# A change to a kernel

A Trainium2 kernel in raw Bass. Each change is traced through the code before it is run; then its result is given, and at the end why.

## The inputs

The reference program's inputs, by name, type and shape:

~~~text
L0_attn_x: float32 [8, 512, 128]
L0_attn_wq: float32 [128, 128]
L0_attn_bq: float32 [128]
L0_attn_wk: float32 [128, 128]
L0_attn_bk: float32 [128]
L0_attn_wv: float32 [128, 128]
L0_attn_bv: float32 [128]
L0_attn_wc: float32 [128, 128]
L0_attn_bc: float32 [128]
L0_ffn_router_w: float32 [8, 128]
L0_ffn_router_b: float32 [8]
L0_ffn_experts_inter: float32 [7, 128, 512]
L0_ffn_experts_out: float32 [7, 512, 128]
L1_attn_Wq: float32 [128, 128]
L1_attn_bq: float32 [128]
L1_attn_Wk: float32 [128, 128]
L1_attn_bk: float32 [128]
L1_attn_Wv: float32 [128, 128]
L1_attn_bv: float32 [128]
L1_attn_Wo: float32 [128, 128]
L1_attn_bo: float32 [128]
L1_ffn_signatures_raw: float32 [64, 128]
L1_ffn_knot_values: float32 [8]
L1_ffn_temperature: float32 [1]
L1_ffn_compress_w1: float32 [128, 32]
L1_ffn_compress_b1: float32 [32]
L1_ffn_compress_w2: float32 [32, 2]
L1_ffn_compress_b2: float32 [2]
L1_ffn_spline_w1: float32 [64, 2, 16]
L1_ffn_spline_b1: float32 [64, 16]
L1_ffn_spline_w2: float32 [64, 16, 1]
L1_ffn_spline_b2: float32 [64, 1]
L1_ffn_directions: float32 [64, 128]
L1_ffn_norm_gamma: float32 [128]
L1_ffn_norm_beta: float32 [128]
L1_ffn_output_scale: float32 [1]
L2_attn_Wq: float32 [128, 1024]
L2_attn_Wk: float32 [128, 1024]
L2_attn_Wv: float32 [128, 1024]
L2_attn_Wo: float32 [1024, 128]
L2_attn_bo: float32 [128]
L2_ffn_W: float32 [32, 128, 128]
L2_ffn_b: float32 [32, 128]
L2_ffn_ids: int32 [8]
L2_ffn_weights: float32 [8]
L3_attn_Wq: float32 [128, 128]
L3_attn_bq: float32 [128]
L3_attn_Wk: float32 [128, 128]
L3_attn_bk: float32 [128]
L3_attn_Wv: float32 [128, 128]
L3_attn_bv: float32 [128]
L3_ffn_gate_w: float32 [8, 128]
L3_ffn_w_up: float32 [8, 128, 512]
L3_ffn_w_down: float32 [8, 512, 128]
~~~

## The kernel

This version passes the check below. Parts that the changes do not touch are left out, as marked.

~~~python
from collections import namedtuple
from contextlib import ExitStack
import numpy as np
import concourse.bass as bass
import concourse.mybir as mybir
F32 = mybir.dt.float32
BF16 = mybir.dt.bfloat16
I32 = mybir.dt.int32
ALU = mybir.AluOpType
ACT = mybir.ActivationFunctionType
AX = mybir.AxisListType
P = 128
D = 128
B, L = 8, 512
TB = L // P
NT = B * TB
BT = 4
NB = 4
# ... lines 19 to 24 stand in the diff
    def __call__(self, ins):
        ins.then_inc(self.sem, 1)
        self.n += 1
        self.eng.wait_ge(self.sem, self.n)
    def free(self, ins):
        ins.then_inc(self.sem, 1)
        self.n += 1
# ... lines 32 to 35 left out
def semaphores(nc, names):
    for n in names.split():
        if n not in ALL_SEMS.made:
            ALL_SEMS.made[n] = ALL_SEMS.ctx.enter_context(nc.semaphore(n))
    return namedtuple("Semaphores", names)(*[ALL_SEMS.made[n] for n in names.split()])
def clear(nc, s):
    cleared = range(min(h.num for h in s), max(h.num for h in s) + 1)
    assert set(cleared) <= {h.num for h in ALL_SEMS.made.values()}
    nc.all_engine_barrier(sems_to_clear=cleared)
NORM_SEMS = "v_chain g_chain a_chain p_chain var_ready rstd_ready xn_ready xnT_psum xnT_ready "
class Norm:
    def __init__(self, nc, ctx, G, s, tag, psum=None, n=1, own_xb=True):
        sb = lambda name, shape, dt=F32: ctx.enter_context(nc.sbuf_tensor(f"{tag}_{name}", shape, dt))
        self.nc, self.G, self.s = nc, G, s
        self.n, self.tiles = n, n * TB
        self.xb = sb("xb", [P, self.tiles, D]) if own_xb else None
# ... lines 52 to 55 left out
        self.xn = sb("xn", [P, self.tiles, D])
        self.xnT = sb("xnT", [P, n * L])
        self.psum = psum if psum is not None else [
            ctx.enter_context(nc.psum_tensor(f"{tag}_psT{i}", [P, L], F32))[:] for i in range(min(n, 2))]
# ... lines 60 to 69 left out
    def tile_statistics(self, dve, do, src, k=0):
        for t in range(k * TB, k * TB + TB):
            do.free(dve.bn_stats(self.stats[:, t, :], src[:, t, :]))
    def aggregate(self, dve, do, k=0):
        dve.wait_ge(self.s.v_chain, do.n)
        for t in range(k * TB, k * TB + TB):
            do.free(dve.bn_aggr(self.mv[:, t, :], self.stats[:, t, :]))
        dve.wait_ge(self.s.v_chain, do.n)
        here = slice(k * TB, k * TB + TB)
        dve.tensor_scalar(self.ve[:, here], self.mv[:, here, 1], EPS, None, ALU.add).then_inc(self.s.var_ready, 1)
    def scale(self, dve, turn, src, dst, k=0):
        dve.wait_ge(self.s.rstd_ready, turn)
        for t in range(k * TB, k * TB + TB):
            dve.tensor_scalar(dst[:, t, :], src[:, t, :], self.mv[:, t, 0:1], self.rstd[:, t:t + 1],
                              ALU.subtract, ALU.mult).then_inc(self.s.xn_ready, 1)
    def gpsimd(self, pool, turn=1):
        for k in range(self.n):
            pool.wait_ge(self.s.var_ready, turn + k)
            here = slice(k * TB, k * TB + TB)
# ... lines 89 to 104 left out
def setup(nc, ctx, inp):
    sb = lambda n, shape, dt=F32: ctx.enter_context(nc.sbuf_tensor(n, shape, dt))
    G = Shared()
    G.x, G.minus_half = sb("x", [P, NT + TB, D]), sb("minus_half", [P, TB])
    G.ident, G.ident16 = sb("ident", [P, P]), sb("ident16", [P, P], BF16)
    G.WcT, G.bcomb = sb("WcT", [D, D]), sb("bcomb", [P, D])
    G.M, G.gateT = sb("M", [D, KINDS, D]), sb("gateT", [D, KINDS])
    G.route = sb("route", [D, KINDS + NCT + COMP_H])
    G.table = sb("table", [NCT, T_ALL])
    G.knots, G.inv_temp, G.out_scale = sb("knots", [P, KINDS]), sb("inv_temp", [P, 1]), sb("out_scale", [P, 1])
    G.cb1, G.cw2, G.cb2 = sb("cb1", [P, COMP_H]), sb("cw2", [P, 2, COMP_H]), sb("cb2", [P, 2])
    G.half_gamma, G.half_beta, G.desc = sb("half_gamma", [P, D]), sb("half_beta", [P, D]), sb("desc", [P, KINDS])
    with ExitStack() as own:
# ... lines 118 to 124 left out
        with nc.Block() as block:
            @block.sync
            def _(sp):
                load_adapters(sp)
                for q in range(4):
                    sp.dma_start(G.x[:, q * NT // 4:(q + 1) * NT // 4, :],
                                  inp["L0_attn_x"].rearrange("b (t p) d -> p (b t) d", p=P)[
                                      :, q * NT // 4:(q + 1) * NT // 4, :]).then_inc(s.x_loaded, 16)
                load_router(sp)
                sp.wait_ge(s.x_loaded, 64)
                sp.wait_ge(router.router_loaded, 32)
            @block.scalar
            def _(act):
                load_linear(act)
                load_spline(act)
                load_segment(act)
                act.wait_ge(linear.gate_loaded, 16)
                act.wait_ge(segment.seg_loaded, 128)
            @block.gpsimd
            def _(pool):
# ... lines 145 to 148 left out
                pool.affine_select(out=G.ident[:], in_=G.ident[:], compare_op=ALU.not_equal, fill=1.0,
                                   base=0, pattern=[[-1, P]], channel_multiplier=1).then_inc(s.made, 1)
# ... lines 151 to 158 left out
            def _(pe):
                pe.wait_ge(s.made, 1)
                turn_adapters(pe)
                multiply_linear(pe)
            @block.vector
            def _(dve):
                combine_adapters(dve)
                make_signatures(dve)
                copy_linear(dve)
# ... lines 168 to 174 left out
            def _(sp):
                for q in range(4):
                    sp.dma_start(out.rearrange("b (t p) d -> p (b t) d", p=P)[
                        :, q * NT // 4:(q + 1) * NT // 4, :],
                        G.x[:, q * NT // 4:(q + 1) * NT // 4, :]).then_inc(s.stored, 16)
                sp.wait_ge(s.stored, 64)
def adapters_prepare(nc, own, G, inp):
    K = inp["L2_ffn_ids"].shape[0]
    so = lambda n, shape, dt=F32: own.enter_context(nc.sbuf_tensor(n, shape, dt))
# ... lines 184 to 199 left out
        do = Chain(dve, s.sum_chain)
# ... lines 201 to 210 left out
    def turn(pe):
        pe.wait_ge(s.sum_ready, 1)
        pe.transpose(psT[:, 0:D], Wsum[:], G.ident[:]).then_inc(s.sumT_psum, 1)
# ... lines 214 to 217 left out
        N = Norm(nc, ctx, G, s, tag, n=NB)
# ... lines 219 to 235 left out
                def _(pool):
                    N.gpsimd(pool)
                @block.scalar
                def _(act):
                    N.scalar(act)
                @block.tensor
                def _(pe):
                    N.tensor(pe)
                    for k in range(NB):
                        pe.wait_ge(s.xnT_ready, k + 1)
                        if k >= 2:
                            pe.wait_ge(s.y_used, k - 1)
                        for t in range(TB):
                            c = (k * TB + t) * P
                            last = pe.matmul(y[k % 2][:, t, :], N.xnT[:, c:c + P], G.WcT[:], start=True, stop=True)
                        last.then_inc(s.y_ready, 1)
# ... lines 252 to 254 left out
def top2_mask(do, dve, T, probs, mask, n):
    full = [P, n, KINDS, KINDS]
# ... lines 257 to 268 left out
def linear_experts_prepare(nc, own, G, inp):
    up, down = inp["L3_ffn_w_upT"], inp["L3_ffn_w_down"]
    E, I = up.shape[0], up.shape[1]
    C = I // P
# ... lines 273 to 294 left out
def before_table(nc, ctx, G):
    G.before = ctx.enter_context(nc.sbuf_tensor("before", [P, KINDS, KINDS], F32))
    s = semaphores(nc, "before_ones before_made")
    def make(pool):
        pool.memset(G.before[:], 1.0).then_inc(s.before_ones, 1)
        pool.wait_ge(s.before_ones, 1)
        pool.affine_select(out=G.before[:], in_=G.before[:], compare_op=ALU.is_gt, fill=0.0, base=0,
                           pattern=[[1, KINDS], [-1, KINDS]], channel_multiplier=0
# ... lines 303 to 305 left out
def linear_experts_ffn(nc, G, tag):
    E = KINDS
    NY = 3
    with ExitStack() as ctx:
        sb = lambda n, shape, dt=F32: ctx.enter_context(nc.sbuf_tensor(f"{tag}_{n}", shape, dt))
# ... lines 311 to 313 left out
        N = Norm(nc, ctx, G, s, tag, [psT[:]], n=NB)
        y = [ctx.enter_context(nc.psum_tensor(f"{tag}_y{i}", [P, 2, 4, D], F32)) for i in range(NY)]
        logits, probs, mask = sb("logits", [P, WT, E]), sb("probs", [P, WT, E]), sb("mask", [P, WT, E])
        m, r = sb("m", [P, WT]), sb("r", [P, WT])
        acc = sb("acc", [P, WT, D])
        T = RankTiles(eq=sb("eq", [P, WT, E, E])[:], gt=sb("gt", [P, WT, E, E])[:], before=G.before[:])
        with nc.Fori(0, B // NB) as b:
            with nc.Block() as block:
                @block.vector
                def _(dve):
                    do = Chain(dve, s.v_chain)
                    N.vector(dve, do, b)
                    dve.wait_ge(s.logits_psum, NB)
                    do(dve.tensor_copy(logits[:], ps_l[:, 0:WT * E].rearrange("p (t e) -> p t e", e=E)))
                    softmax_rows(do, dve, s.shifted, probs[:], logits[:], m[:], WT)
                    dve.wait_ge(s.exp_ready, 1)
# ... lines 330 to 334 left out
                    def add_expert(t, e):
                        if e == 0:
                            dve.wait_ge(s.y_ready, t + 1)
                        else:
                            dve.wait_ge(s.v_chain, added[t])
# ... lines 340 to 357 left out
                    dve.wait_ge(s.y_used, WT)
# ... lines 359 to 361 left out
                def _(pool):
                    N.gpsimd(pool)
                @block.scalar
                def _(act):
                    N.scalar(act)
                    act.wait_ge(s.shifted, 1)
                    act.activation(probs[:], probs[:], ACT.Exp).then_inc(s.exp_ready, 1)
                @block.tensor
                def _(pe):
                    N.tensor(pe)
                    for k in range(NB):
                        pe.wait_ge(s.xnT_ready, k + 1)
# ... lines 374 to 376 left out
                        last.then_inc(s.logits_psum, 1)
                    for t in range(WT):
                        if t >= NY:
                            pe.wait_ge(s.y_used, t - NY + 1)
                        for h in range(2):
                            last = pe.matmul(y[t % NY][:, h], N.xnT[:, t * P:(t + 1) * P],
                                             G.M[:, 4 * h:4 * h + 4, :], start=True, stop=True)
                        last.then_inc(s.y_ready, 1)
            clear(nc, s)
def capacity_experts_prepare(nc, ctx, G, inp):
# ... lines 387 to 393 stand in the diff
        dma.dma_start(G.router_b[:], row_layout(inp["L0_ffn_router_b"])).then_inc(s.router_loaded, 16)
    def make(pool):
        pool.memset(G.ones[:], 1.0).then_inc(s.ones_set, 1)
# ... lines 397 to 420 stand in the diff
            logits, probs = so("logits", [P, WT, KINDS]), so("probs", [P, WT, KINDS])
            m, r, noop = so("m", [P, WT]), so("r", [P, WT]), so("noop", [P, WT])
            T = RankTiles(eq=so("eq", [P, WT, KINDS, KINDS])[:], gt=so("gt", [P, WT, KINDS, KINDS])[:],
                          before=G.before[:])
            mk, xo = so("mk", [P, WT, KINDS]), so("xo", [P, WT, D])
# ... lines 426 to 431 stand in the diff
                        N.vector(dve, do, b)
                        dve.wait_ge(s.logits_psum, 1)
                        do(dve.tensor_tensor(logits[:], ps_l[:, 0:WT * KINDS].rearrange("p (t e) -> p t e", e=KINDS),
                                             G.router_b[:].unsqueeze(1).to_broadcast([P, WT, KINDS]), ALU.add))
                        softmax_rows(do, dve, s.shifted, probs[:], logits[:], m[:], WT)
                        dve.wait_ge(s.exp_ready, 1)
                        do(dve.tensor_reduce(m[:], probs[:], AX.X, ALU.add))
                        do(dve.reciprocal(r[:], m[:]))
                        do(dve.tensor_tensor(probs[:], probs[:], r[:].unsqueeze(2).to_broadcast([P, WT, KINDS]),
# ... lines 441 to 446 left out
                        do.free(dve.tensor_copy(wts[:, tiles, :], probs[:]))
                        do(dve.tensor_scalar(noop[:], probs[:, :, E], 0.5, None, ALU.mult))
                        for t in range(WT):
                            do.free(dve.scalar_tensor_tensor(out=xo[:, t, :], in0=N.xn[:, t, :], scalar=noop[:, t:t + 1],
                                                             in1=N.xb[:, t, :], op0=ALU.mult, op1=ALU.add))
                        dve.wait_ge(s.v_chain, do.n)
                        do(dve.tensor_copy(G.x[:, tiles, :], xo[:]))
                    @block.gpsimd
                    def _(pool):
                        N.gpsimd(pool)
# ... lines 457 to 464 stand in the diff
                    def _(pe):
                        N.tensor(pe)
                        pe.wait_ge(s.xnT_ready, NB)
                        for t in range(WT):
                            last = pe.matmul(ps_l[:, t * KINDS:(t + 1) * KINDS], N.xnT[:, t * P:(t + 1) * P],
                                             G.routerT[:], start=True, stop=True)
                        last.then_inc(s.logits_psum, 1)
# ... lines 472 to 597 stand in the diff
    G.seg_w = {n: sb(f"seg_{n}", [D, D]) for n in ("wq", "wk", "wv", "wc")}
    G.seg_bq, G.seg_bk = sb("seg_bq", [D, 1]), sb("seg_bk", [D, 1])
    G.seg_bv, G.seg_bc = sb("seg_bv", [P, D]), sb("seg_bc", [P, D])
    G.seg_P = sb("seg_P", [P, SB, TB, P])
    s = semaphores(nc, "seg_loaded seg_cleared")
# ... lines 603 to 613 left out
def segment_attention(nc, G, tag):
    SEG = 32
    NS = L // SEG
    ST = P // SEG
    SCALE = float(np.float32(1.0) / np.sqrt(np.float32(8)))
    with ExitStack() as ctx:
        sb = lambda n, shape, dt=F32: ctx.enter_context(nc.sbuf_tensor(f"{tag}_{n}", shape, dt))
        pb = lambda n: [ctx.enter_context(nc.psum_tensor(f"{tag}_ps_{n}{j}", [P, 512], F32)) for j in range(SB)]
        s = semaphores(nc, NORM_SEMS + "xg_ready q_psum k_psum v_psum vg_psum qk_ready v_ready vg_ready s_psum sg_psum "
                       "shifted exp_ready p_ready pg_ready pgT_psum pgT_ready fused_psum gout_psum fused_ready out_psum")
        q_ps, k_ps, v_ps, g_ps = pb("q"), pb("k"), pb("v"), pb("g")
        N = Norm(nc, ctx, G, s, tag, [x[:] for x in k_ps], n=SB)
        qT, kT, v = sb("qT", [D, SB, L]), sb("kT", [D, SB, L]), sb("v", [P, SB, TB, D])
        xg, vg = sb("xg", [D, SB, NS]), sb("vg", [NS, SB, D])
# ... lines 628 to 633 left out
        batches = range(SB)
        with nc.Fori(0, B // SB) as b:
            with nc.Block() as block:
                @block.vector
                def _(dve):
                    do = Chain(dve, s.v_chain)
                    N.vector(dve, do, b)
                    for j in batches:
                        dve.wait_ge(s.xnT_ready, j + 1)
                        dve.tensor_copy(xg[:, j], N.xnT[:, j * L:(j + 1) * L:SEG]).then_inc(s.xg_ready, 1)
# ... lines 644 to 651 left out
                    for j in batches:
                        dve.wait_ge(s.s_psum, j + 1)
                        S4 = k_ps[j][:].rearrange("p (t k) -> p t k", k=P)
                        for i in range(ST):
                            rows = slice(i * SEG, (i + 1) * SEG)
# ... lines 657 to 666 left out
                    for j in batches:
# ... lines 668 to 672 left out
                        for i in range(ST):
                            rows = slice(i * SEG, (i + 1) * SEG)
# ... lines 675 to 701 left out
                def _(pool):
                    N.gpsimd(pool)
# ... lines 704 to 718 left out
                def _(pe):
                    N.tensor(pe)
                    for j in batches:
                        pe.wait_ge(s.xnT_ready, j + 1)
                        here = slice(j * L, (j + 1) * L)
# ... lines 724 to 763 left out
COMP_H = 32
NCT = KINDS * KINDS
T_W1, T_B1, T_W2, T_B2, T_DIR = 0, 2 * GRID, 3 * GRID, 4 * GRID, 4 * GRID + 1
T_ALL = T_DIR + D
def spline_prepare(nc, own, G, inp):
# ... lines 769 to 785 left out
        for to, of in loads:
            dma.dma_start(to, of).then_inc(s.sp_loaded, 16)
    def make(pool):
        pool.iota(G.desc[:], pattern=[[-1, KINDS]], base=KINDS, channel_multiplier=0,
                  allow_small_or_imprecise_dtypes=True).then_inc(s.desc_made, 1)
        pool.wait_ge(s.desc_made, 1)
    def signatures(dve):
        do = Chain(dve, s.sp_chain)
# ... lines 794 to 813 left out
def spline_ffn(nc, G, tag):
    NR = KINDS + NCT + COMP_H
    with ExitStack() as ctx:
        sb = lambda n, shape, dt=F32: ctx.enter_context(nc.sbuf_tensor(f"{tag}_{n}", shape, dt))
# ... lines 818 to 820 left out
        with ExitStack() as own:
# ... lines 822 to 824 left out
            with nc.Fori(0, B // NB) as b:
                tiles = bass.ds(b * WT, WT)
                with nc.Block() as block:
                    @block.vector
                    def _(dve):
                        do = Chain(dve, s.v_chain)
                        N.vector(dve, do, b)
                        dve.wait_ge(s.xn_ready, WT)
                        do(dve.tensor_copy(xn_all[:, tiles, :], N.xn[:]))
                    @block.gpsimd
                    def _(pool):
                        N.gpsimd(pool)
                    @block.scalar
                    def _(act):
                        N.scalar(act)
                        for k in range(NB):
                            act.wait_ge(s.route_psum, k + 1)
                            act.activation(route[:, bass.ds(b * WT + k * TB, TB), :], r_ps[k % 2][:, :, 0:NR], ACT.Copy
                                           ).then_inc(s.a_chain, 1)
# ... lines 844 to 856 left out
        with ExitStack() as own:
            so = lambda n, shape, dt=F32: own.enter_context(nc.sbuf_tensor(f"{tag}_{n}", shape, dt))
# ... lines 859 to 917 left out
                def _(act):
                    act.wait_ge(s.to_exp, 1)
                    act.activation(sc[:], sc[:], ACT.Exp, scale=-1.0).then_inc(s.exp_ready, 1)
                    act.wait_ge(s.to_exp, 2)
                    act.activation(sc[:], sc[:], ACT.Exp, scale=-1.0).then_inc(s.exp_ready, 1)
                    act.wait_ge(s.pre_gelu, 1)
                    act.activation(h[:], h[:], ACT.Gelu).then_inc(s.gelu_ready, 1)
                    act.wait_ge(s.pre_tanh, 1)
                    act.activation(comp[:], cpre[:], ACT.Tanh).then_inc(s.tanh_ready, 1)
                    act.wait_ge(s.tanh_ready, 1)
# ... lines 928 to 941 left out
                    def _(act):
                        act.activation(ch[:], chosen[:, tiles].rearrange("p t c j -> p t (c j)"), ACT.Copy
                                       ).then_inc(s.chosen_here, 1)
                        for k in range(NB):
                            act.wait_ge(s.chosenT_psum, k + 1)
                            act.activation(chT[:, k], chT_ps[k % 2][:], ACT.Copy).then_inc(s.chosenT_ready, 1)
                            act.wait_ge(s.rows_psum, k + 1)
                            act.activation(rows[:, k * TB:(k + 1) * TB], row_ps[k % 2][:, :, 0:T_ALL], ACT.Copy
                                           ).then_inc(s.rows_ready, 1)
# ... lines 951 to 967 left out
                    def _(pool):
                        N.gpsimd(pool)
# ... lines 970 to 1001 left out
SHIFT = 6 * W8
PRODUCTS = (("h", "h"), ("h", "m"), ("m", "h"), ("h", "l"), ("l", "h"), ("m", "m"))
def narrow_prepare(nc, ctx, G, inp, k):
    sb = lambda n, shape, dt=F32: ctx.enter_context(nc.sbuf_tensor(f"n{k}_{n}", shape, dt))
    R = f"L{k}_attn_"
    scale = float(np.float32(1.0) / np.sqrt(np.float32(W8)))
    G.nw = sb("w", [D, 3 * D])
    G.nb = sb("b", [P, 3 * D])
# ... lines 1010 to 1012 left out
        G.nwo, G.nbo = sb("wo", [D, D]), sb("bo", [P, D])
        G.rope = sb("rope", [P, 2, TB, W8 // 2])
        loads += [(G.nwo[:], inp[R + "Wo"]), (G.nbo[:], row_layout(inp[R + "bo"])), (G.rope[:], inp["rope"])]
    G.lanes = [sb(f"lanes{i}", [P, TB, 2 * H, LANE], BF16) for i in range(2 if k == 1 else 1)]
    G.v_pad = [sb(f"v_pad{i}", [P, TB, H, 32]) for i in range(2)]
# ... lines 1018 to 1021 left out
            def _(sp):
                for to, of in loads:
                    sp.dma_start(to, of).then_inc(s.nw_loaded, 16)
                sp.wait_ge(s.nw_loaded, 16 * len(loads))
            @block.gpsimd
            def _(pool):
                do = Chain(pool, s.lanes_cleared)
                do.free(pool.memset(G.v_pad[0][:], 0.0))
                do(pool.memset(G.v_pad[1][:], 0.0))
                for i in range(2):
                    do(pool.memset(G.v_pad[i][:, :, :, W8], 1.0))
            @block.vector
            def _(dve):
                do = Chain(dve, s.lanes_set)
                for lanes in G.lanes:
                    do(dve.memset(lanes[:], 0.0))
                    do(dve.memset(lanes[:, :, H:, SHIFT:SHIFT + 3], 1.0))
                dve.wait_ge(s.nw_loaded, 16 * len(loads))
                for w in (G.nw, G.nb):
                    do(dve.tensor_scalar(w[:, 0:D], w[:, 0:D], scale, None, ALU.mult))
        clear(nc, s)
def narrow_attention(nc, G, k, tag):
    once = k == 1
    QH = 4
# ... lines 1046 to 1049 left out
    UNITS = PAIRS * PU
    QUADS = PAIRS // 2
    NA, NK = (3, 2) if once else (4, 2)
    NS, NF, NR = 3, 3, 4
# ... lines 1054 to 1060 left out
        sb = lambda n, shape, dt=F32: ctx.enter_context(nc.sbuf_tensor(f"{tag}_{n}", shape, dt))
        pb = lambda n, shape, dt=F32: ctx.enter_context(nc.psum_tensor(f"{tag}_ps_{n}", shape, dt))
# ... lines 1063 to 1074 left out
        N = Norm(nc, ctx, G, s, tag, [ot_flat], own_xb=False)
# ... lines 1076 to 1563 left out
WH = 64
NS = 2
def wide_prepare(nc, ctx, G, inp):
    sb = lambda n, shape, dt=F32: ctx.enter_context(nc.sbuf_tensor(f"w_{n}", shape, dt))
    I = H * WH
    G.ww = {n: sb(n, [D, I]) for n in ("Wq", "Wk", "Wv")}
    G.wwo, G.wbo = sb("wo", [P, I // P, D]), sb("bo", [P, D])
    G.alibi = sb("alibi", [P, H, L])
# ... lines 1572 to 1577 left out
            def _(sp):
                for n, w in G.ww.items():
                    sp.dma_start(w[:], inp["L2_attn_" + n]).then_inc(s.ww_loaded, 16)
                sp.dma_start(G.wwo[:], inp["L2_attn_Wo"].rearrange("(c p) d -> p c d", p=P)).then_inc(s.ww_loaded, 16)
                sp.dma_start(G.wbo[:], row_layout(inp["L2_attn_bo"])).then_inc(s.ww_loaded, 16)
                sp.wait_ge(s.ww_loaded, 80)
            @block.gpsimd
            def _(pool):
                do = Chain(pool, s.distance_ready)
                do(pool.iota(distance[:], pattern=[[-1, L]], base=(TB - 1) * P, channel_multiplier=1,
                             allow_small_or_imprecise_dtypes=True))
                do(pool.affine_select(out=distance[:], in_=distance[:], compare_op=ALU.is_ge, fill=-1e30,
                                      base=(TB - 1) * P, pattern=[[-1, L]], channel_multiplier=1))
            @block.vector
            def _(dve):
                dve.wait_ge(s.distance_ready, 2)
                for h in range(H):
                    dve.tensor_scalar(G.alibi[:, h, :], distance[:], float(slopes[h]), None, ALU.mult
                                      ).then_inc(s.alibi_ready, 1)
                dve.wait_ge(s.alibi_ready, H)
        clear(nc, s)
def wide_attention(nc, G, tag):
# ... lines 1600 to 1604 left out
    UNITS = PAIRS * PU
    NF, NP = 3, 8
    with ExitStack() as ctx:
        sb = lambda n, shape, dt=F32: ctx.enter_context(nc.sbuf_tensor(f"{tag}_{n}", shape, dt))
        pb = lambda n, shape, dt=F32: ctx.enter_context(nc.psum_tensor(f"{tag}_ps_{n}", shape, dt))
# ... lines 1610 to 1616 left out
        N = Norm(nc, ctx, G, s, tag, [misc[:]], own_xb=False)
        spare = [o_ps[0], o_ps[1], acc_ps, st[0], st[1]]
        xnT = [N.xnT, sb("xnT1", [P, L])]
# ... lines 1620 to 1622 left out
        neg_max, total, rec = sb("neg_max", [P, UNITS]), sb("total", [P, UNITS]), sb("rec", [P, UNITS])
# ... lines 1624 to 1849 left out
            def _(pool):
                for j in range(B):
                    N.gpsimd(pool, j + 1)
                    pool.wait_ge(s.rstd_ready, j + 1)
# ... lines 1854 to 1931 left out
        G = setup(nc, ctx, inp)
# ... lines 1933 to 1955 left out
    turned = {"L3_ffn_w_upT": a.pop("L3_ffn_w_up").transpose(0, 2, 1), "L3_ffn_gate_wT": a.pop("L3_ffn_gate_w").T}
# ... lines 1957 to 1980 left out
~~~

## The check

Each version is built for the chip and then run in the instruction-level simulator with its race detector on. The run must end, and the outputs must be finite and agree with the reference within bounds. A version can fail by a data race, a semaphore race, a deadlock, NaN or inf, wrong values, a read of memory that it has not written, or a refusal by the build. The simulator fills memory that was never written with NaN and refuses most reads of bytes that still belong to an earlier tile. The race detector takes semaphore waits and drains, with what follows from them, as order. Queue order serves between TensorE's matmuls and transposes, except in the row-tile case below; on another engine it does not order a compute instruction's write after an earlier compute instruction's read, whatever the distance. It also counts as data races, when nothing orders them, two engines on one PSUM bank and 32-partition quadrant, reads included; two matmuls from different row tiles of one tiling mode into one bank and quadrant; and two Pool instructions in which different Q7 cores both read or both write the same 16 partitions, the cores being counted from each operand's start partition. A wait on an engine's compute instruction covers its earlier compute instructions. Most reads of SBUF or PSUM bytes last written under another tensor's name are refused, padding included.

## Change 1, to the kernel above

~~~diff
--- before.py
+++ after.py
@@ -19,6 +19,8 @@
 WT = NB * TB
 EPS = 1e-5
 KINDS = 8
+CAP = -(-B * L // KINDS)
+SLOT_TILES = CAP // P
 class Chain:
     def __init__(self, eng, sem):
         self.eng, self.sem, self.n = eng, sem, 0
@@ -387,7 +389,6 @@
     sb = lambda n, shape, dt=F32: ctx.enter_context(nc.sbuf_tensor(n, shape, dt))
     G.routerT, G.router_b = sb("routerT", [D, KINDS]), sb("router_b", [P, KINDS])
     G.upto, G.ones = sb("upto", [P, P]), sb("ones", [P, P])
-    G.batch_no = sb("batch_no", [P, NT])
     s = semaphores(nc, "router_loaded ones_set upto_made")
     def load(dma):
         dma.dma_start(G.routerT[:], inp["L0_ffn_router_wT"]).then_inc(s.router_loaded, 16)
@@ -397,24 +398,22 @@
         pool.wait_ge(s.ones_set, 1)
         pool.affine_select(out=G.upto[:], in_=G.ones[:], compare_op=ALU.is_ge, fill=0.0, base=0,
                            pattern=[[1, P]], channel_multiplier=-1).then_inc(s.upto_made, 1)
-        pool.iota(G.batch_no[:], pattern=[[1, B], [0, TB]], base=1, channel_multiplier=0,
-                  allow_small_or_imprecise_dtypes=True).then_inc(s.upto_made, 1)
-        pool.wait_ge(s.upto_made, 2)
+        pool.wait_ge(s.upto_made, 1)
     return s, load, make
 def capacity_experts_ffn(nc, G, inp, tag):
     E = KINDS - 1
     I = inp["L0_ffn_experts_inter"].shape[2]
     C = I // P
-    CAP = -(-B * L // KINDS)
+    Q = SLOT_TILES
+    PARTS = 5
     with ExitStack() as ctx:
         sb = lambda n, shape, dt=F32: ctx.enter_context(nc.sbuf_tensor(f"{tag}_{n}", shape, dt))
-        xnT_all = sb("xnT_all", [D, B * L])
+        dram = lambda n: nc.dram_tensor(f"{tag}_{n}", (B * L + CAP, D), F32, kind="Internal").ap()
+        by_tile = lambda ap: ap.rearrange("(t p) d -> p t d", p=P)
         wts, mask = sb("wts", [P, NT, KINDS]), sb("mask", [P, NT, KINDS])
-        Wi, Wo = sb("Wi", [D, E, I]), sb("Wo", [P, E, C, D])
-        rows_dram = nc.dram_tensor(f"{tag}_combine_rows", (KINDS, B * L), F32, kind="Internal").ap()
-        batches = sb("batches", [1, 1], I32)
+        xn_rows, x_rows = dram("xn_rows"), dram("x_rows")
         with ExitStack() as own:
-            s = semaphores(nc, NORM_SEMS + "logits_psum shifted exp_ready")
+            s = semaphores(nc, NORM_SEMS + "logits_psum shifted exp_ready xn_stored")
             N = Norm(nc, own, G, s, tag, n=NB)
             so = lambda n, shape, dt=F32: own.enter_context(nc.sbuf_tensor(f"{tag}_{n}", shape, dt))
             ps_l = own.enter_context(nc.psum_tensor(tag + "_ps_l", [P, 512], F32))
@@ -426,6 +425,11 @@
             with nc.Fori(0, B // NB) as b:
                 tiles = bass.ds(b * WT, WT)
                 with nc.Block() as block:
+                    @block.sync
+                    def _(sp):
+                        sp.wait_ge(s.xn_ready, WT)
+                        sp.dma_start(by_tile(xn_rows)[:, tiles, :], N.xn[:]).then_inc(s.xn_stored, 16)
+                        sp.wait_ge(s.xn_stored, 16)
                     @block.vector
                     def _(dve):
                         do = Chain(dve, s.v_chain)
@@ -457,8 +461,6 @@
                     @block.scalar
                     def _(act):
                         N.scalar(act)
-                        act.wait_ge(s.xnT_ready, NB)
-                        act.activation(xnT_all[:, bass.ds(b * (NB * L), NB * L)], N.xnT[:], ACT.Copy).then_inc(s.a_chain, 1)
                         act.wait_ge(s.shifted, 1)
                         act.activation(probs[:], probs[:], ACT.Exp).then_inc(s.exp_ready, 1)
                     @block.tensor
@@ -472,126 +474,230 @@
                 clear(nc, s)
         with ExitStack() as own:
             so = lambda n, shape, dt=F32: own.enter_context(nc.sbuf_tensor(f"{tag}_{n}", shape, dt))
-            s = semaphores(nc, "v_chain experts_loaded counts_psum kept_ready rows_psum rows_ready rows_stored")
-            prefix = own.enter_context(nc.psum_tensor(tag + "_ps_prefix", [P, 512], F32))
-            total = own.enter_context(nc.psum_tensor(tag + "_ps_total", [P, 512], F32))
-            rows_ps = own.enter_context(nc.psum_tensor(tag + "_ps_rows", [KINDS, 4, 512], F32))
-            tot, incl, keep = (so(n, [P, NT, KINDS]) for n in ("tot", "incl", "keep"))
-            ones_r, top = so("ones_r", [P, NT]), so("top", [P, 2])
-            rows = so("rows", [KINDS, B * L])
+            pb = lambda n, shape: own.enter_context(nc.psum_tensor(f"{tag}_ps_{n}", shape, F32))
+            s = semaphores(nc, "v_chain counted empty_stored experts_loaded x_stored x_loaded counts_psum told_ready one_hot_ready "
+                               "slots_psum slots_copied index_ready turned xT_ready up_psum hidden_ready "
+                               "out_psum y_ready "
+                               "gathered0_0 gathered0_1 gathered0_2 gathered0_3 gathered1_0 gathered1_1 gathered1_2 gathered1_3 "
+                               "scattered_0 scattered_1 scattered_2 scattered_3")
+            gathered = ((s.gathered0_0, s.gathered0_1, s.gathered0_2, s.gathered0_3),
+                        (s.gathered1_0, s.gathered1_1, s.gathered1_2, s.gathered1_3))
+            scattered = (s.scattered_0, s.scattered_1, s.scattered_2, s.scattered_3)
+            tile_no, token_no, slot_tile, empty_row = (so(n, [P, w]) for n, w in (
+                ("tile_no", NT), ("token_no", 1), ("slot_tile", Q), ("empty_row", Q)))
+            row_no, row16 = so("row_no", [P, P]), so("row16", [P, P], BF16)
+            Wi, Wo = so("Wi", [D, E, I]), so("Wo", [P, E, C, D])
+            tot, incl, kept, weight = (so(n, [P, NT, KINDS]) for n in ("tot", "incl", "kept", "weight"))
+            at_tile, code = so("at_tile", [P, NT, KINDS]), so("code", [P, KINDS, NT], BF16)
+            ones_r, part = so("ones_r", [P, NT]), so("part", [P, 3, NT, KINDS], BF16)
+            here, told = so("here", [P, NT, E, Q], BF16), so("told", [P, NT, E, Q, PARTS], BF16)
+            one_hot = so("one_hot", [P, 2, NT, P], BF16)
+            slots, w_slot = so("slots", [P, 2, Q, PARTS]), so("w_slot", [P, E, Q])
+            row, none, index = so("row", [P, Q]), so("none", [P, Q]), so("index", [P, E, Q], I32)
+            xg, xT = so("xg", [P, 2, Q, D]), so("xT", [D, 2, CAP])
+            hidden, y = so("hidden", [P, 2, C, CAP]), so("y", [P, 2, Q, D])
+            slots_ps, xT_ps = [pb(f"slots{i}", [P, 512]) for i in range(2)], pb("xT", [D, CAP])
+            up, out_ps = pb("up", [P, C, CAP]), pb("out", [P, Q, D])
+            prefix, total = xT_ps, out_ps[:].rearrange("p q d -> p (q d)")
+            slots_of = lambda e: slots_ps[e % 2][:, 0:Q * PARTS]
             with nc.Block() as block:
                 @block.sync
                 def _(sp):
+                    sp.dma_start(by_tile(xn_rows)[:, NT:, :], G.x[:, NT:, :]).then_inc(s.empty_stored, 16)
                     sp.dma_start(Wi[:], inp["L0_ffn_experts_inter"].rearrange("e d i -> d e i")
                                  ).then_inc(s.experts_loaded, 16)
                     sp.dma_start(Wo[:], inp["L0_ffn_experts_out"].rearrange("e (c p) d -> p e c d", p=P)
                                  ).then_inc(s.experts_loaded, 16)
-                    sp.wait_ge(s.experts_loaded, 32)
-                    sp.wait_ge(s.rows_ready, 8)
-                    sp.dma_start(rows_dram, rows[:]).then_inc(s.rows_stored, 16)
-                    sp.wait_ge(s.rows_stored, 16)
+                    sp.dma_start(by_tile(x_rows), G.x[:]).then_inc(s.x_stored, 16)
+                    sp.wait_ge(s.x_stored, 16)
+                    for q in range(Q):
+                        sp.wait_ge(scattered[q], 16 * E)
+                    for i in range(4):
+                        tiles = slice(i * NT // 4, (i + 1) * NT // 4)
+                        sp.dma_start(G.x[:, tiles, :], by_tile(x_rows)[:, tiles, :]).then_inc(s.x_loaded, 16)
+                    sp.wait_ge(s.x_loaded, 64)
                 @block.tensor
                 def _(pe):
+                    def find_slots(e):
+                        pe.wait_ge(s.one_hot_ready, e + 1)
+                        if e == 0:
+                            pe.wait_ge(s.told_ready, 1)
+                        if e >= 2:
+                            pe.wait_ge(s.slots_copied, e - 1)
+                        for t in range(NT):
+                            last = pe.matmul(slots_of(e), one_hot[:, e % 2, t, :],
+                                             told[:, t, e].rearrange("p q c -> p (q c)"), start=(t == 0), stop=(t == NT - 1))
+                        last.then_inc(s.slots_psum, 1)
+                    def turn(e):
+                        if e:
+                            pe.wait_ge(s.xT_ready, e)
+                        for q in range(Q):
+                            pe.wait_ge(gathered[e % 2][q], 16 * (e // 2 + 1))
+                            last = pe.transpose(xT_ps[:, q * P:(q + 1) * P], xg[:, e % 2, q, :], G.ident[:])
+                        last.then_inc(s.turned, 1)
+                    def upward(e):
+                        pe.wait_ge(s.xT_ready, e + 1)
+                        if e == 0:
+                            pe.wait_ge(s.experts_loaded, 32)
+                        for c in range(C):
+                            if e:
+                                pe.wait_ge(s.hidden_ready, (e - 1) * C + c + 1)
+                            pe.matmul(up[:, c, :], Wi[:, e, c * P:(c + 1) * P], xT[:, e % 2, :], start=True, stop=True
+                                      ).then_inc(s.up_psum, 1)
+                    def downward(e):
+                        pe.wait_ge(s.hidden_ready, C * (e + 1))
+                        if e:
+                            pe.wait_ge(s.y_ready, e)
+                        for q in range(Q):
+                            for c in range(C):
+                                last = pe.matmul(out_ps[:, q, :], hidden[:, e % 2, c, q * P:(q + 1) * P],
+                                                 Wo[:, e, c, :], start=(c == 0), stop=(c == C - 1))
+                        last.then_inc(s.out_psum, 1)
                     flat = mask[:].rearrange("p t e -> p (t e)")
                     pe.matmul(prefix[:, 0:NT * KINDS], G.upto[:], flat, start=True, stop=True)
                     pe.matmul(total[:, 0:NT * KINDS], G.ones[:], flat, start=True, stop=True
                               ).then_inc(s.counts_psum, 1)
-                    pe.wait_ge(s.kept_ready, 1)
-                    for g in range(NT // TB):
-                        if g >= 4:
-                            pe.wait_ge(s.rows_ready, g - 3)
-                        for t in range(TB):
-                            last = pe.transpose(rows_ps[:, g % 4, t * P:(t + 1) * P], keep[:, g * TB + t, :], G.ident[:])
-                        last.then_inc(s.rows_psum, 1)
+                    find_slots(0)
+                    find_slots(1)
+                    for e in range(E):
+                        turn(e)
+                        if e:
+                            downward(e - 1)
+                        upward(e)
+                        if e + 2 < E:
+                            find_slots(e + 2)
+                    downward(E - 1)
                 @block.vector
                 def _(dve):
                     do = Chain(dve, s.v_chain)
                     te = lambda ap: ap[:, 0:NT * KINDS].rearrange("p (t e) -> p t e", e=KINDS)
+                    full = [P, NT, E, Q]
+                    def mark_rows(e):
+                        if e >= 2:
+                            dve.wait_ge(s.slots_psum, e - 1)
+                        dve.tensor_tensor(one_hot[:, e % 2], row16[:].unsqueeze(1).to_broadcast([P, NT, P]),
+                                          code[:, e, :].unsqueeze(2).to_broadcast([P, NT, P]), ALU.is_equal
+                                          ).then_inc(s.one_hot_ready, 1)
+                    def read_slots(e):
+                        dve.wait_ge(s.slots_psum, e + 1)
+                        sl = slots[:, e % 2]
+                        do(dve.tensor_copy(sl.rearrange("p q c -> p (q c)"), slots_of(e)))
+                        dve.engine_nop().then_inc(s.slots_copied, 1)
+                        do.free(dve.scalar_tensor_tensor(out=row[:], in0=sl[:, :, 0], scalar=float(P), in1=sl[:, :, 1],
+                                                         op0=ALU.mult, op1=ALU.add))
+                        do(dve.scalar_tensor_tensor(out=none[:], in0=sl[:, :, 0], scalar=0.0, in1=empty_row[:],
+                                                    op0=ALU.is_equal, op1=ALU.mult))
+                        do(dve.scalar_tensor_tensor(out=index[:, e, :], in0=row[:], scalar=float(-P), in1=none[:],
+                                                    op0=ALU.add, op1=ALU.add))
+                        dve.engine_nop().then_inc(s.index_ready, 1)
+                        do(dve.tensor_tensor(w_slot[:, e, :], sl[:, :, 2], sl[:, :, 3], ALU.add))
+                        do.free(dve.tensor_tensor(w_slot[:, e, :], w_slot[:, e, :], sl[:, :, 4], ALU.add))
+                    def weigh(e):
+                        dve.wait_ge(s.v_chain, do.n)
+                        dve.wait_ge(s.out_psum, e + 1)
+                        if e >= 2:
+                            for q in range(Q):
+                                dve.wait_ge(scattered[q], 16 * (e - 1))
+                        dve.tensor_tensor(y[:, e % 2], out_ps[:], w_slot[:, e, :].unsqueeze(2).to_broadcast([P, Q, D]),
+                                          ALU.mult).then_inc(s.y_ready, 1)
                     do(dve.memset(ones_r[:], 1.0))
+                    dve.wait_ge(s.counted, 6)
                     dve.wait_ge(s.counts_psum, 1)
                     do(dve.tensor_copy(tot[:], te(total)))
-                    for e in range(KINDS):
+                    for e in range(E):
                         do.free(dve.tensor_tensor_scan(incl[:, :, e], ones_r[:], tot[:, :, e], 0.0,
                                                        ALU.mult, ALU.add))
+                    do.free(dve.tensor_copy(incl[:, :, E], tot[:, :, E]))
                     dve.wait_ge(s.v_chain, do.n)
                     do(dve.tensor_tensor(incl[:], incl[:], tot[:], ALU.subtract))
-                    do(dve.tensor_tensor(keep[:], te(prefix), incl[:], ALU.add))
-                    do(dve.tensor_scalar(keep[:], keep[:], float(CAP), 0.5, ALU.is_le, ALU.mult))
-                    do(dve.tensor_tensor(keep[:], keep[:], wts[:], ALU.mult))
-                    dve.engine_nop().then_inc(s.kept_ready, 1)
-                    do(dve.tensor_scalar(incl[:], incl[:], float(CAP), None, ALU.is_lt))
-                    do(dve.tensor_scalar(tot[:], tot[:], 0.0, None, ALU.is_gt))
-                    do(dve.tensor_tensor(incl[:], incl[:], tot[:], ALU.mult))
-                    do(dve.tensor_tensor(incl[:], incl[:], G.batch_no[:].unsqueeze(2).to_broadcast([P, NT, KINDS]),
-                                         ALU.mult))
-                    do(dve.tensor_reduce(top[:, 0:1], incl[:, :, 0:E], AX.XY, ALU.max))
-                    do(dve.tensor_copy(batches[:], top[0:1, 0:1]))
-                    for g in range(NT // TB):
-                        dve.wait_ge(s.rows_psum, g + 1)
-                        dve.tensor_copy(rows[:, g * L:(g + 1) * L], rows_ps[:, g % 4, :]).then_inc(s.rows_ready, 1)
+                    do(dve.tensor_tensor(incl[:], te(prefix), incl[:], ALU.add))
+                    do.free(dve.scalar_tensor_tensor(out=kept[:], in0=incl[:], scalar=float(CAP), in1=mask[:],
+                                                     op0=ALU.is_le, op1=ALU.mult))
+                    do(dve.tensor_scalar(at_tile[:], incl[:], float(P), None, ALU.is_gt))
+                    for q in range(2, Q):
+                        do(dve.scalar_tensor_tensor(out=at_tile[:], in0=incl[:], scalar=float(P * q), in1=at_tile[:],
+                                                    op0=ALU.is_gt, op1=ALU.add))
+                    do.free(dve.scalar_tensor_tensor(out=weight[:], in0=wts[:], scalar=0.5, in1=kept[:],
+                                                     op0=ALU.mult, op1=ALU.mult))
+                    do(dve.scalar_tensor_tensor(out=incl[:], in0=at_tile[:], scalar=float(-P), in1=incl[:],
+                                                op0=ALU.mult, op1=ALU.add))
+                    do(dve.tensor_tensor(code[:].rearrange("p e t -> p t e"), incl[:], kept[:], ALU.mult))
+                    mark_rows(0)
+                    do.free(dve.tensor_tensor(here[:], at_tile[:, :, 0:E].unsqueeze(3).to_broadcast(full),
+                                              slot_tile[:].unsqueeze(1).unsqueeze(1).to_broadcast(full), ALU.is_equal))
+                    for i in range(3):
+                        do(dve.tensor_copy(part[:, i], weight[:]))
+                        if i < 2:
+                            do(dve.tensor_tensor(weight[:], weight[:], part[:, i], ALU.subtract))
+                    do.free(dve.tensor_tensor(told[:, :, :, :, 0], here[:],
+                                              tile_no[:].unsqueeze(2).unsqueeze(3).to_broadcast(full), ALU.mult))
+                    do.free(dve.tensor_scalar(told[:, :, :, :, 1], here[:], token_no[:, 0:1], None, ALU.mult))
+                    for i in range(3):
+                        do.free(dve.tensor_tensor(told[:, :, :, :, 2 + i], here[:],
+                                                  part[:, i, :, 0:E].unsqueeze(3).to_broadcast(full), ALU.mult))
+                    dve.wait_ge(s.v_chain, do.n)
+                    dve.engine_nop().then_inc(s.told_ready, 1)
+                    mark_rows(1)
+                    read_slots(0)
+                    for e in range(E):
+                        if e + 2 < E:
+                            mark_rows(e + 2)
+                        if e + 1 < E:
+                            read_slots(e + 1)
+                        weigh(e)
+                @block.scalar
+                def _(act):
+                    for e in range(E):
+                        act.wait_ge(s.turned, e + 1)
+                        if e >= 2:
+                            act.wait_ge(s.up_psum, C * (e - 1))
+                        act.activation(xT[:, e % 2, :], xT_ps[:], ACT.Copy).then_inc(s.xT_ready, 1)
+                        if e >= 2:
+                            act.wait_ge(s.out_psum, e - 1)
+                        for c in range(C):
+                            act.wait_ge(s.up_psum, e * C + c + 1)
+                            act.activation(hidden[:, e % 2, c, :], up[:, c, :], ACT.Relu).then_inc(s.hidden_ready, 1)
+                @block.gpsimd
+                def _(pool):
+                    def gather(e):
+                        pool.wait_ge(s.index_ready, e + 1)
+                        if e >= 2:
+                            pool.wait_ge(s.turned, e - 1)
+                        for q in range(Q):
+                            at = bass.IndirectOffsetOnAxis(ap=index[:, e, q:q + 1], axis=0)
+                            pool.indirect_dma_start(out=xg[:, e % 2, q, :], out_offset=None, in_=xn_rows, in_offset=at
+                                                    ).then_inc(gathered[e % 2][q], 16)
+                    def scatter(e):
+                        pool.wait_ge(s.y_ready, e + 1)
+                        if e:
+                            for q in range(Q):
+                                pool.wait_ge(scattered[q], 16 * e)
+                        for q in range(Q):
+                            at = bass.IndirectOffsetOnAxis(ap=index[:, e, q:q + 1], axis=0)
+                            pool.indirect_dma_start(out=x_rows, out_offset=at, in_=y[:, e % 2, q, :], in_offset=None,
+                                                    compute_op=ALU.add).then_inc(scattered[q], 16)
+                    def count(to, step, n, base, by_row):
+                        pool.iota(to[:], pattern=[[step, n]], base=base, channel_multiplier=by_row,
+                                  allow_small_or_imprecise_dtypes=True).then_inc(s.counted, 1)
+                    count(row_no, 1, P, 1, 0)
+                    count(tile_no, 1, NT, 1, 0)
+                    count(token_no, 0, 1, 0, 1)
+                    count(slot_tile, 1, Q, 0, 0)
+                    count(empty_row, P, Q, B * L + P, 1)
+                    pool.wait_ge(s.counted, 5)
+                    pool.tensor_copy(row16[:], row_no[:]).then_inc(s.counted, 1)
+                    pool.wait_ge(s.empty_stored, 16)
+                    gather(0)
+                    gather(1)
+                    pool.wait_ge(s.x_stored, 16)
+                    for e in range(E):
+                        scatter(e)
+                        if e + 2 < E:
+                            gather(e + 2)
+                    for q in range(Q):
+                        pool.wait_ge(scattered[q], 16 * E)
+                    pool.dma_reset()
             clear(nc, s)
-        with ExitStack() as own:
-            so = lambda n, shape, dt=F32: own.enter_context(nc.sbuf_tensor(f"{tag}_{n}", shape, dt))
-            s = semaphores(nc, "weights_here up_psum hidden_ready hidden_used sumT_ready "
-                                    "out_psum v_chain x_here")
-            up = own.enter_context(nc.psum_tensor(tag + "_ps_up", [P, C, 512], F32))
-            sumT_ps = own.enter_context(nc.psum_tensor(tag + "_ps_sumT", [D, L], F32))
-            out_ps = own.enter_context(nc.psum_tensor(tag + "_ps_out", [P, TB, D], F32))
-            hidden = so("hidden", [P, 2, C, L])
-            sumT, xb, xm = so("sumT_sb", [D, L]), so("xb3", [P, TB, D]), so("xm", [D, L])
-            weight = so("weight", [P, E, L])
-            n_batches = nc.values_load(batches[0:1, 0:1], min_val=0, max_val=B)
-            with nc.Fori(0, n_batches) as b:
-                with nc.Block() as block:
-                    @block.sync
-                    def _(sp):
-                        for e in range(E):
-                            sp.dma_start(weight[:, e, :], rows_dram[e, bass.ds(b * L, L)].partition_broadcast(P)
-                                         ).then_inc(s.weights_here, 16)
-                        sp.wait_ge(s.weights_here, 16 * E)
-                    @block.scalar
-                    def _(act):
-                        act.activation(xm[:], xnT_all[:, bass.ds(b * L, L)], ACT.Copy).then_inc(s.x_here, 1)
-                        act.wait_ge(s.hidden_used, E * C)
-                        act.activation(sumT[:], sumT_ps[:], ACT.Copy).then_inc(s.sumT_ready, 1)
-                    @block.tensor
-                    def _(pe):
-                        def hidden_of(e, c):
-                            if e >= 1:
-                                pe.wait_ge(s.hidden_ready, (e - 1) * C + c + 1)
-                            pe.matmul(up[:, c, :], Wi[:, e, c * P:(c + 1) * P], xm[:], start=True, stop=True
-                                      ).then_inc(s.up_psum, 1)
-                        pe.wait_ge(s.x_here, 1)
-                        for c in range(C):
-                            hidden_of(0, c)
-                        for e in range(E):
-                            for c in range(C):
-                                if e + 1 < E:
-                                    hidden_of(e + 1, c)
-                                pe.wait_ge(s.hidden_ready, e * C + c + 1)
-                                last = pe.matmul(sumT_ps[:], Wo[:, e, c, :], hidden[:, e % 2, c, :],
-                                                 start=(e == 0 and c == 0), stop=(e == E - 1 and c == C - 1))
-                                last.then_inc(s.hidden_used, 1)
-                        pe.wait_ge(s.sumT_ready, 1)
-                        for t in range(TB):
-                            last = pe.transpose(out_ps[:, t, :], sumT[:, t * P:(t + 1) * P], G.ident[:])
-                        last.then_inc(s.out_psum, 1)
-                    @block.vector
-                    def _(dve):
-                        do = Chain(dve, s.v_chain)
-                        for e in range(E):
-                            dve.wait_ge(s.weights_here, 16 * E)
-                            for c in range(C):
-                                dve.wait_ge(s.up_psum, e * C + c + 1)
-                                if e >= 2:
-                                    dve.wait_ge(s.hidden_used, (e - 2) * C + c + 1)
-                                dve.scalar_tensor_tensor(out=hidden[:, e % 2, c, :], in0=up[:, c, :], scalar=0.0,
-                                                         in1=weight[:, e, :], op0=ALU.max, op1=ALU.mult
-                                                         ).then_inc(s.hidden_ready, 1)
-                        do(dve.tensor_copy(xb[:], G.x[:, bass.ds(b * TB, TB), :]))
-                        dve.wait_ge(s.out_psum, 1)
-                        do(dve.tensor_tensor(G.x[:, bass.ds(b * TB, TB), :], out_ps[:], xb[:], ALU.add))
-                clear(nc, s)
 SB = 2
 def segment_attention_prepare(nc, ctx, G, inp):
     sb = lambda n, shape, dt=F32: ctx.enter_context(nc.sbuf_tensor(n, shape, dt))
~~~

### Trace

1. Hunks in order.
 - Constants `CAP` and `SLOT_TILES`: 4096/8 = 512 and 4.
 - Prepare: `G.batch_no` and its iota go; the `upto_made` wait drops from 2 to 1.
 - Head of the ffn: DRAM `xn_rows` and `x_rows`, (4608, 128) each; `xnT_all`, `rows_dram` and `batches` go.
 - First loop: a sync DMA `N.xn` -> `xn_rows`, semaphore `xn_stored`; the ACT copy to `xnT_all` goes.
 - Second block: slot tables, bf16 one-hot matmuls, indirect gathers, double-buffered experts, accumulating scatters, reload of `G.x`.
 - The dynamic third loop goes.

2. `upto_made`: one increment remains and the wait is for 1. The name `batch_no` appears in no printed line of the version after the change. This closes.

3. First loop. `sp.wait_ge(s.xn_ready, WT)` needs 16; `scale` increments once per tile, 4 groups of 4, so 16 means every tile. The DMA is awaited with `xn_stored` at 16, `xn_stored` is in `s`, and `clear` resets it. Trips b=0 and 1 write tiles 0..15 and 16..31. The next trip's writes to `N.xn` come after the barrier. The removed ACT increment on `a_chain` followed `N.scalar(act)`; no printed line waits for its value.

4. Tail rows. `by_tile(xn_rows)` has 36 tiles and `G.x` has NT+TB = 36, so `[:, NT:, :]` is four tiles on both sides. Who writes `G.x[:, NT:, :]`? The x loads cover tiles 0..31 only. The deciding initialisation would be in the omitted setup lines (145 to 148 among them). Unresolved; the allocation already has that extra size, so nothing printed shows the tail unwritten.

5. Index arithmetic. `tile_no` is 1..32, `token_no` 0..127, and `row_no` 1..128, all exact in bf16. `incl` becomes the 1-based rank. Rank 1: `at_tile` 0, code 1. Rank 129: `at_tile` 1, code 1. Rank 512: `at_tile` 3, code 128. Rank 513: `kept` 0, code 0, which matches no row. The matmul over 32 tiles sums one non-zero term per slot, giving tile and token; 128·tile + token − 128 is the token's row. An empty slot gives −128 + 4224 + 128q + p = 4096 + 128q + p, at most 4607: in bounds, and unique. The int32 output is exact below 2^24.
 The weight in three bf16 parts keeps the fp32 value to rounding, and relu followed by the output product times weight equals the old order. Column E of `incl` is copied from `tot`, so no column is unwritten.

6. DVE ordering before the experts. `kept` uses `do.free`, but the following `do(at_tile)` waits for the running count, so `weight` and `code` read finished data. `incl` is rewritten only after the `at_tile` chain's waits. `here` is covered by the first `do` in the parts loop; `told` is covered by the explicit wait before the `told_ready` nop. The Trainium skill warns that DVE order alone does not make a read-after-write safe; each such pair here has a `v_chain` wait. Operands have at most three free dims, as `full` in `top2_mask` does.

7. `read_slots`. Is `slots[:, e % 2]` overwritten under a pending read? The last free add of e−2 is counted, and `read_slots(e-1)` waits past it. `row` and `none` are read by a `do` each trip. `weigh` waits for `do.n` before reading `w_slot`. `mark_rows(2)` waits `slots_psum` 1, meaning `find_slots(0)` has finished reading that one-hot half. Closed.

8. PSUM. slots 2 banks, xT 1, out 1, up C; C is `I // P` = 512 // 128 = 4. C up to 4 fits eight banks; the previous block took C + 2. `prefix` aliases `xT_ps` under the same tensor; `turn(0)` depends on gathered, on `index_ready`, on DVE reading the prefix. `total` aliases `out_ps`, and `downward(0)` comes later by the same chain. DVE copies slots bank e%2 while PE writes the other; `find_slots(e)` waits `slots_copied` e−1. `turn(e)` waits `xT_ready` e; `upward(e)` waits `hidden_ready` (e−1)C+c+1 per bank; `downward(e)` waits `y_ready` e. In `out_ps` each q group finishes before the next start clears the bank's bits, so nothing partial is lost.

9. SBUF halves. xT for e≥2 waits `up_psum` C(e−1), all of `upward(e-2)`. hidden waits `out_psum` e−1. xg waits `turned` e−1. y waits all four `scattered` at 16(e−1). Trip e=2: `up_psum` C, `out_psum` 1, `turned` 1, `scattered` 16, each matching expert 0.

10. Cycle check. PE's first trip needs gather(0), then `find_slots(2)` needs `mark_rows(2)`, which DVE issues before `weigh(0)`. PE e=1 needs gather(1), fed by `read_slots(1)`, also before `weigh(0)`. `downward(0)` then releases `weigh(0)`, scatter(0), gather(2); `read_slots(2)` in DVE trip 1 feeds its index. Middle trip e=3: `turn(3)` needs gather(3), after scatter(1), after `y_ready` 2, after `downward(1)` in PE trip 2. Last: `downward(6)` waits `y_ready` 6 and hidden 7C. Gathered parity 0 ends at 64, for e=6: 16·4. No cycle.

11. Indirect DMAs. Could scatters of two experts collide on a row? scatter(e) waits all four semaphores at 16e first. Within one expert the four q run together on distinct rows; the Trainium skill requires unique indices in one DMA and separation between accumulates on the same bytes, and both hold. One DMA per semaphore is in flight, so partial counts cannot mix. Scatter waits `x_stored`; the reload waits 16·7 on each q. Gather's tail waits `empty_stored`.

12. `counted`: five iotas, wait 5, cast, 6; DVE waits 6. The cast and iota operands are SBUF, legal for Pool. `x_loaded` is also a setup name; its clearing is in omitted setup lines. Unwaited last `turned` and `slots_copied` increments are covered by later waits on the same engines. `dma_reset` follows completion of every scatter, and the gathers precede those.

13. SBUF space: with I=512 the second block totals near 90 KiB, against about 82 KiB before plus outer tensors; growth is small.

14. Weighing: no fault is established. Riskiest is the accumulating scatter into `x_rows`, closed by `pool.wait_ge(scattered[q], 16 * e)` and distinct row indices. Remaining doubt: initial contents of `G.x[:, NT:, :]` and the semaphore clear in setup. A pass is forecast.

Verdict before the run: it passes the check (chance of passing: 69 in 100).

### Result

The version passed the check. It also gave the right result on a Trainium2 chip.

## Why change 1 passed

A near version failed with a semaphore race:

~~~text
SemaphoreRace: Pool (I-3215) drains, which waits for semaphore $148 gathered1 to reach 384, the software DGE's count for the DMAs it queued on it, but the semaphore is at 192 after being decremented or cleared without a dma_reset: on hardware Pool is still waiting (dma_reset the semaphore before clearing it).
~~~

From that version to this one (the hunks that bear on the fault; 5 others are left out):

~~~diff
--- before.py
+++ after.py
@@ -688,5 +695,7 @@
                         if e + 2 < E:
                             gather(e + 2)
-                    pool.wait_ge(s.scattered, 16 * Q * E)
+                    for q in range(Q):
+                        pool.wait_ge(scattered[q], 16 * E)
+                    pool.dma_reset()
             clear(nc, s)
 SB = 2
~~~

The riskiest place is the end of the second block, where `clear(nc, s)` zeroes semaphores that Pool's software-generated DMAs have incremented. The message states the deciding rule: the software DGE keeps its own count per semaphore, so `dma_reset` must come before the clear.

The near version ended with `pool.wait_ge(s.scattered, 16 * Q * E)` and then the clear. One pass puts experts 1, 3 and 5 on `gathered1`, four DMAs each: 12 × 16 = 192. The message expects 384, twice that, with the semaphore at 192. Likely a second pass ran after the clear with the first 192 still counted; the lines that repeat the block are left out.

The passing version adds `pool.dma_reset()` after `pool.wait_ge(scattered[q], 16 * E)`. By then no gather is outstanding: each scatter follows `y_ready`, which follows PE's waits on `gathered`.

The same diff splits the semaphores per `q`. The Trainium skill's DMA page advises one semaphore per in-flight slot, but the message does not complain of sharing. A version with only the reset, or only the split, is not run.

The trace in hindsight. The forecast was right. Steps 9 to 11 carried it, checking buffer reuse, the cross-engine cycle and the scatters. The line behind the near version's failure got only one clause in step 12, which places `dma_reset` after the scatters but never says that the clear depends on it.

Step 12 is false in "Unwaited last `turned`": `act.wait_ge(s.turned, e + 1)` with e = 6 waits for 7, the last of seven increments.

The pass settles for the simulator step 4's doubt over `G.x[:, NT:, :]`, step 12's over `x_loaded`, and the fit in PSUM and SBUF. Steps 4 and 12 rested on left-out lines.

To carry over. When a change adds DMAs that Pool queues by software and then clears their semaphores for reuse, check that every such DMA has completed and that a `dma_reset` stands before the clear.
